# A change to a kernel

A Trainium2 kernel in raw Bass. Each change is traced through the code before it is run; then its result is given, and at the end why.

## The inputs

The reference program's inputs, by name, type and shape:

~~~text
L0_attn_hidden_states: float32 [8, 256, 512]
L0_attn_w_in: float32 [1284, 512]
L0_attn_conv_w: float32 [768, 4]
L0_attn_conv_b: float32 [768]
L0_attn_A_log: float32 [4]
L0_attn_D: float32 [4]
L0_attn_dt_bias: float32 [4]
L0_attn_w_out: float32 [512, 512]
L0_attn_ln1_w: float32 [512]
L0_attn_ln2_w: float32 [512]
L0_attn_gate_w: float32 [1792, 512]
L0_attn_up_w: float32 [1792, 512]
L0_attn_down_w: float32 [512, 1792]
L0_ffn_W_up: float32 [512, 512]
L0_ffn_gate_w: float32 [4, 512]
L0_ffn_expert_bias: float32 [4]
L0_ffn_lora_A: float32 [4, 8, 512]
L0_ffn_lora_B: float32 [4, 512, 8]
~~~

## The kernel

This version passes the check below. Parts that the changes do not touch are left out, as marked.

~~~python
from contextlib import ExitStack
import concourse.bass as bass
from concourse import mybir
F32 = mybir.dt.float32
F16 = mybir.dt.float16
BF16 = mybir.dt.bfloat16
I32 = mybir.dt.int32
ALU = mybir.AluOpType
ACT = mybir.ActivationFunctionType
AX = mybir.AxisListType
P = 128
D = 512
KB = D // P
SEQ = 256
TILES = SEQ // P
GROUPS = 8
H = 4
TAPS = 4
FBLK = 14
XBC = 6
E = 4
# ... lines 22 to 29 stand in the diff
S_LATE = S_MIX + 3 * (FBLK - EARLY)
S_LIN = 52
UNITS = S_LIN + KB
SLOTS = UNITS + SHIFT
# ... lines 34 to 51 left out
    def __init__(self, eng, sem, per, wait=None):
        self.eng, self.sem, self.per, self.wait = eng, sem, per, wait or eng.wait_ge
    def group(self, g):
        self.g, self.k = g, 0
    def __call__(self, ins, wait=True):
# ... lines 57 to 60 left out
    def close(self):
        assert self.k == self.per, (self.sem, self.k)
def build(nc, x, w_in, w_dt, w_out, w_gate, w_up, w_down, w_lin, w_gl, lora_b, cols, rows, ln_rows, out):
# ... lines 64 to 66 left out
    with ctx:
        def sb(name, shape, dt=F32):
            return ctx.enter_context(nc.sbuf_tensor(name, shape, dt))
# ... lines 70 to 72 left out
        def sem(name):
            if name not in made:
                made[name] = ctx.enter_context(nc.semaphore(name))
            return made[name]
        W = sb("weights", [P, SLOTS, 512])
        wo = sb("w_out_t", [P, KB, 512])
        Wh = W[:].bitcast(F16).rearrange("p u (s n) -> p u s n", s=2)
        dt_raw = sb("dt_raw", [P, KB, H])[:]
        dt_w = sb("dt_w", [P, 2, KB, H], F16)
        gl_w = sb("gl_w", [P, 2, KB, E + E * R], F16)
# ... lines 83 to 93 left out
        ones = sb("ones", [P, P])
# ... lines 95 to 101 stand in the diff
        h01 = sb("h01", [P, TILES, D])
        hn = sb("hn", [P, TILES, D])
        ht = sb("ht", [P, 2, KB, SEQ], F16)
        pad = sb("conv_pad", [P, XBC, TAPS - 1 + SEQ])
        xbc = sb("xbc", [P, XBC, SEQ])
        sz = sb("silu_z", [P, H, SEQ])
        tok = sb("tok", [P, 3, P])
# ... lines 109 to 111 left out
        dts = sb("dts", [P, 6, TILES, H])
        a_t = sb("a_t", [P, TILES, H])
        ra = sb("ra", [P, TILES, H, P])
        dec = sb("dec", [P, TILES, H, P])
        w0 = sb("w0", [P, H])
        tdt = hn[:].rearrange("p t (h q) -> p t h q", h=H)
        xw = hn[:, 0].rearrange("p (h q) -> p h q", h=H)
        ce = hn[:, 1].rearrange("p (h q) -> p h q", h=H)
        y = sb("y", [P, H, SEQ])
        ss = sb("sumsq", [P, 2, TILES])
        h2t = sb("h2t", [P, 2, KB, SEQ], F16)
# ... lines 123 to 128 stand in the diff
        h3t = sb("h3t", [P, 2, KB, SEQ], F16)
        gl_raw = h3t[:, 1].rearrange("p k q -> p (k q)").bitcast(F32)[:, 0:KB * (E + E * R)]\
# ... lines 131 to 148 left out
        GU = [ps("gu0"), ps("gu1")]
        ACC = [ps("acc0"), ps("acc1")]
        WA = [ps("wa0"), ps("wa1"), ps("wa2")]
        WC = ps("wc")
        T_IN, T_GATE, T_UP, T_DOWN, T_LIN = range(5)
# ... lines 154 to 169 stand in the diff
        def pieces_of(t):
# ... lines 171 to 221 stand in the diff
            return GU[0] if alone(g) and b == 1 else WC
        def u_bank(g, j):
            return ACC[j] if alone(g) else WC
        split_d, split_p, small_split = sem("split_d"), sem("split_p"), sem("small_split")
        s_piece = [sem(f"piece{n}_loaded") for n in range(len(PIECES))]
        wo_loaded = sem("wo_loaded")
        small_loaded, lora_loaded = sem("small_loaded"), sem("lora_loaded")
        x_loaded, xc_loaded, stored = sem("x_loaded"), sem("xc_loaded"), sem("stored")
        masks_made = sem("masks_made")
        def prev(g, per, k, eng, s):
            if not (isinstance(g, int) and g == 0):
# ... lines 233 to 239 stand in the diff
                step(i + 1, i, i - 1)
            step(None, GROUPS - 1, GROUPS - 2)
            step(None, None, GROUPS - 1)
        @block.sync
        def _(sp):
# ... lines 245 to 277 left out
        def _(pool):
# ... lines 279 to 282 left out
            nc.gpsimd.memset(pad[:, :, 0:TAPS - 1], 0.0).then_inc(masks_made, 1)
            nc.gpsimd.memset(c_half[:, 0:2], -0.5).then_inc(masks_made, 1)
            nc.gpsimd.memset(c_half[:, 2:4], -1.0).then_inc(masks_made, 1)
            pool.wait_ge(masks_made, 7)
            nc.gpsimd.affine_select(out=ident[:], in_=ident[:], compare_op=ALU.not_equal, fill=1.0, base=0,
                                    pattern=[[-1, P]], channel_multiplier=1).then_inc(masks_made, 1)
            nc.gpsimd.affine_select(out=tri[:], in_=tri[:], compare_op=ALU.is_ge, fill=0.0, base=0,
                                    pattern=[[1, P]], channel_multiplier=-1).then_inc(masks_made, 1)
            nc.gpsimd.affine_select(out=below[:], in_=below[:], compare_op=ALU.is_gt, fill=0.0, base=0,
                                    pattern=[[-1, P]], channel_multiplier=1).then_inc(masks_made, 1)
            pool.wait_ge(masks_made, 10)
# ... lines 294 to 315 stand in the diff
                chain(nc.gpsimd.tensor_scalar(dst, var, factor, shift, ALU.mult, ALU.add))
                nc.gpsimd.tensor_tensor(dst, dst, c_half[:, 0:TILES], ALU.pow).then_inc(ready, 1)
            def a_norm(g):
                wait_apart(sem("stats_a_ready"), g + 1)
                inv_std(chain_a, s_a[:, 1], mv_a[:, :, 1], 1.0 + EPS, EPS * EPS, sem("rstd2_a_ready"))
                inv_std(chain_a, s_a[:, 0], mv_a[:, :, 1], 1.0, EPS, sem("rstd_a_ready"))
            def a_scan_in(g):
# ... lines 323 to 329 left out
            def a_tdt(g):
                for j in range(TILES):
                    nc.gpsimd.tensor_tensor(tdt[:, j], tri[:].unsqueeze(1).broadcast_to([P, H, P]),
                                            dts[:, 4, j].unsqueeze(2).broadcast_to([P, H, P]), ALU.mult)\
                        .then_inc(sem("tdt_ready"), 1)
            def a_xd(g):
                prev(g, 2, 2, pool, sem("o_ps_ready"))
                wait_apart(sem("xbc_ready"), g * 3 + 1)
                for h in range(H):
                    nc.gpsimd.tensor_scalar(y[:, h], xbc[:, 0], rowt[:, 4 + h:5 + h], None, ALU.mult)\
                        .then_inc(sem("xd_ready"), 1)
            def a_xw(g):
# ... lines 342 to 353 stand in the diff
                inv_std(chain_a, ss[:, 1], ss[:, 0], 1.0 / D, EPS, sem("rms_ready"))
# ... lines 355 to 363 left out
            def step(a, b, c):
                if a is not None:
                    chain_a.group(a)
                if c is not None:
# ... lines 368 to 393 stand in the diff
                if a is not None:
                    a_ce(a)
# ... lines 396 to 398 left out
                if a is not None:
                    a_rms(a)
                    chain_a.close()
# ... lines 402 to 407 stand in the diff
            chain_a = Chain(eng, sem("act_a"), 2)
# ... lines 409 to 430 stand in the diff
                    prev(g, 2, 2, eng, sem("z_ps_ready"))
                    nc.scalar.activation(ht[:, 0, 2 * b:2 * b + 2].rearrange("p k s -> p (k s)"),
                                         WA[b][:], ACT.Copy).then_inc(sem("ht_hi"), 1)
            XB_BANK = [2, 0, 1]
            def a_conv(g, b):
# ... lines 436 to 440 left out
                    prev(g, 1, 1, eng, sem("ce_ready"))
                    prev(g, 4, 4, eng, sem("xd_ready"))
                for m in range(2):
                    c = 2 * b + m
                    nc.scalar.activation(xbc[:, c], src[:, m * SEQ:(m + 1) * SEQ], ACT.Identity,
                                         bias=conv_b[:, c:c + 1],
                                         scale=cw[:, c * TAPS + TAPS - 1:c * TAPS + TAPS])\
                        .then_inc(sem("tap_ready"), 1)
                nc.scalar.activation(pad[:, 2 * b:2 * b + 2, TAPS - 1:],
                                     src[:].rearrange("p (m s) -> p m s", m=2), ACT.Copy)\
                    .then_inc(sem("pad_ready"), 1)
            def a_silu(g, b):
                eng.wait_ge(sem("conv_ready"), g * XBC + 2 * b + 2)
                nc.scalar.activation(xbc[:, 2 * b:2 * b + 2], xbc[:, 2 * b:2 * b + 2], ACT.Silu)\
                    .then_inc(sem("xbc_ready"), 1)
# ... lines 456 to 462 stand in the diff
                chain_a(nc.scalar.activation(dts[:, 1], dts[:, 0], ACT.Abs))
                chain_a(nc.scalar.activation(dts[:, 2], dts[:, 1], ACT.Exp, scale=-1.0))
                nc.scalar.activation(dts[:, 3], dts[:, 2], ACT.Ln, bias=1.0).then_inc(sem("log_ready"), 1)
            def a_tok(g):
                eng.wait_ge(sem("tok_ps_ready"), g + 1)
                prev(g, 2, 2, eng, sem("y_ps_ready"))
                nc.scalar.activation(tok[:].rearrange("p m s -> p (m s)"), WA[2][:, 0:3 * P], ACT.Copy)\
                    .then_inc(sem("tok_ready"), 1)
            def a_exp(g, n):
# ... lines 472 to 485 stand in the diff
                if j == 0:
                    prev(g, 2, 2, eng, sem("h2t_ps_ready"))
                nc.scalar.activation(hn[:, j], h01[:, j], ACT.Square, accum_out=ss[:, 0, j:j + 1])\
                    .then_inc(sem("sumsq_ready"), 1)
            def a_t2(g):
                for b in range(2):
                    eng.wait_ge(sem("h2t_ps_ready"), g * 2 + b + 1)
                    prev(g, FBLK, FBLK, eng, sem("gu_ready"))
                    nc.scalar.activation(h2t[:, 0, 2 * b:2 * b + 2].rearrange("p k s -> p (k s)"),
                                         WA[1 + b][:], ACT.Copy).then_inc(sem("h2t_hi"), 1)
# ... lines 496 to 522 left out
            def c_u(g, j):
                eng.wait_ge(sem("u_ps_ready"), g * 2 + j + 1)
                nc.scalar.activation(h3[:, j], u_bank(g, j)[:], ACT.Copy, scale=inv_lin).then_inc(sem("u_ready"), 1)
# ... lines 526 to 532 left out
                    8: lambda g: c_u(g, 0), 9: lambda g: c_u(g, 1)}
# ... lines 534 to 544 stand in the diff
                    if a is not None and f in A_AT:
                        A_AT[f](a)
                    if c is not None and f in C_AT:
# ... lines 548 to 553 stand in the diff
            setup = Chain(dve, sem("dve_setup"), 0)
            setup.group(0)
# ... lines 556 to 558 left out
            chain_a = Chain(dve, sem("dve_a"), 20, wait_apart)
            chain_c = Chain(dve, sem("dve_c"), 19, wait_apart)
            def ln_row(n):
# ... lines 562 to 571 left out
            def prep_norms(n):
# ... lines 573 to 575 left out
                nc.vector.tensor_tensor_reduce(
# ... lines 577 to 580 left out
                    .then_inc(sem("gram_read"), 1)
                dve.wait_ge(sem("gram_read"), m + 1)
            def small_max(raw, col):
                m = norms[:, col:col + 1]
                setup(nc.vector.tensor_reduce(m, raw, AX.XY, ALU.max, apply_absolute_value=True))
# ... lines 586 to 594 stand in the diff
                for t in range(t0, t1):
                    nc.vector.tensor_scalar(square[:, (t - t0) * P:(t - t0 + 1) * P], ident[:], big[:, t:t + 1],
# ... lines 597 to 603 stand in the diff
                setup(nc.vector.tensor_scalar(m, m, TINY_SQ, BF_SLACK, ALU.max, ALU.mult))
                setup(nc.vector.tensor_single_scalar(m.bitcast(I32), m.bitcast(I32), 24, ALU.logical_shift_right))
                setup(nc.vector.tensor_scalar(m.bitcast(I32), m.bitcast(I32), -1, EXP_TOP, ALU.mult, ALU.add))
# ... lines 607 to 612 stand in the diff
                    setup(nc.vector.tensor_scalar(cw[:], conv_w, inv_in, None, ALU.mult))
# ... lines 614 to 620 stand in the diff
                    setup(nc.vector.tensor_scalar(up_to_act, act_scale, inv_up, None, ALU.mult))
                if c == 2:
# ... lines 623 to 634 stand in the diff
                setup(nc.vector.tensor_tensor(lora_rest, lora_raw, lora_1[:], ALU.subtract))
                setup(nc.vector.tensor_copy(lora_2[0:n], lora_rest[0:n]))
                setup(nc.vector.tensor_tensor(lora_2[0:n], lora_rest[0:n], lora_2[0:n], ALU.subtract))
                setup(nc.vector.tensor_copy(lora_2[n:2 * n], lora_raw[n:2 * n]))
# ... lines 639 to 664 stand in the diff
                chain(nc.vector.bn_aggr(mv[:, 0], st[:, 0]), wait=False)
                nc.vector.bn_aggr(mv[:, 1], st[:, 1]).then_inc(done, 1)
            def a_stats(g):
                dve.wait_ge(x_loaded, g * 16 + 16)
                prev(g, 1, 1, dve, sem("rstd_a_ready"))
                stats(chain_a, xa, stats_a, mv_a, sem("stats_a_ready"))
            def a_center(g):
# ... lines 672 to 693 left out
                                            ALU.subtract).then_inc(sem("ht_ready"), 1)
            def a_conv(g, b):
                dve.wait_ge(sem("pad_ready"), g * 3 + b + 1)
# ... lines 697 to 703 left out
                            ins.then_inc(sem("conv_ready"), 1)
# ... lines 705 to 709 left out
                        dve.wait_ge(sem("conv_part"), g * 6 + b * 2 + k + 1)
# ... lines 711 to 717 stand in the diff
                dve.wait_ge(sem("log_ready"), g + 1)
                v, e, log, t, s = dts[:, 0], dts[:, 2], dts[:, 3], dts[:, 1], dts[:, 5]
# ... lines 720 to 731 left out
            def flat(t):
                return t.rearrange("p h q -> p (h q)")
            def a_dec(g, j):
                dve.wait_ge(sem("exp_ready"), g * 3 + j + 1)
# ... lines 736 to 742 left out
            def a_att(g, j):
                dve.wait_ge(sem("att_ps_ready"), g * 2 + j + 1)
                nc.vector.tensor_tensor(flat(dec[:, j]), flat(dec[:, j]), WA[[2, 1][j]][:], ALU.mult)\
                    .then_inc(sem("attw_ready"), 1)
# ... lines 747 to 749 left out
                dve.wait_ge(sem("sz_ready"), g * 2 + 2)
# ... lines 751 to 755 left out
            def a_h1(g, j):
                dve.wait_ge(sem("o_ps_ready"), g * 2 + j + 1)
                nc.vector.tensor_tensor(h01[:, j], WA[[2, 0][j]][:], h01[:, j], ALU.add)\
                    .then_inc(sem("h1_ready"), 1)
            def a_h2(g, j):
                dve.wait_ge(sem("rms_ready"), g + 1)
                nc.vector.scalar_tensor_tensor(hn[:, j], h01[:, j], ss[:, 1, j:j + 1], lnt[:, 1],
                                               ALU.mult, ALU.mult).then_inc(sem("h2_ready"), 1)
# ... lines 764 to 856 left out
            A_AT = {1: lambda g: a_t1(g), 2: lambda g: a_conv(g, 0), 3: lambda g: (a_conv(g, 1), a_dtv(g)),
# ... lines 858 to 860 left out
                    12: lambda g: (a_h2(g, 0), a_h2(g, 1))}
            C_AT = {1: lambda g: c_x1(g), 2: lambda g: c_stats2(g), 3: lambda g: c_h3(g), 4: lambda g: c_t3(g, 0),
# ... lines 863 to 885 stand in the diff
                    if f == 0:
                        if a is not None and not (isinstance(a, int) and a == 0):
# ... lines 888 to 898 left out
                if b is not None:
# ... lines 900 to 905 stand in the diff
            def mm(dst, left, right, start, stop):
                return nc.tensor.matmul(dst, left, right, start=start, stop=stop)
            PAIRS = [(0, 0), (0, 1), (1, 0)]
            def split_product(dst, lefts, rights, start=True, stop=True):
                todo = [(lf[a], rt[b]) for lf, rt in zip(lefts, rights) for a, b in PAIRS]
                for n, (lf, rt) in enumerate(todo):
                    last = mm(dst, lf, rt, start and n == 0, stop and n == len(todo) - 1)
                return last
            def weight(u, k):
                return [Wh[:, u, s, k * P:(k + 1) * P] for s in range(2)]
            def tokens(t, k, j=None):
                q = slice(0, SEQ) if j is None else slice(j * P, j * P + P)
                return [t[:, s, k, q] for s in range(2)]
            def transposed(src, bank, b, ready):
                for k in range(2):
                    for j in range(TILES):
# ... lines 922 to 939 stand in the diff
                        last = mm(gram_bank(n)[:, (u - a) * P:(u - a + 1) * P], v, v, k == 0, k == KB - 1)
                last.then_inc(sem("gram_ready"), 1)
            def spread(c):
                t0, t1 = CHAINS[c]
                pe.wait_ge(sem("diag_ready"), t1)
                mm(WC[:, 0:(t1 - t0) * P], ones[:], square[:, 0:(t1 - t0) * P], True, True)\
                    .then_inc(sem("spread_ready"), 1)
            def a_t1(g):
# ... lines 948 to 953 left out
            def channels(g, units, bank, ready):
                for m, u in enumerate(units):
                    if isinstance(g, int) and g == 0:
                        wait_split(pe, [u])
                    last = split_product(bank[:, m * SEQ:(m + 1) * SEQ], [weight(u, k) for k in range(KB)],
                                         [tokens(ht, k) for k in range(KB)])
                last.then_inc(ready, 1)
            def a_in(g, b):
                pe.wait_ge(sem("ht_ready"), g * 2 + 2)
                if b == 0:
# ... lines 964 to 979 stand in the diff
                for n, (c, j) in enumerate([(0, 0), (0, 1), (1, 0)]):
                    last = nc.tensor.transpose(WA[2][:, n * P:(n + 1) * P], xbc[:, c, j * P:(j + 1) * P], ident[:])
                last.then_inc(sem("tok_ps_ready"), 1)
            def flat(t):
# ... lines 984 to 990 stand in the diff
                mm(WA[[0, 1, 0][n]][:], (below if n < TILES else ones)[:], flat(ra[:, min(n, 1)]), True, True)\
                    .then_inc(sem("dec_ps_ready"), 1)
            def a_att(g, j):
                if j == 0:
                    pe.wait_ge(sem("tok_ready"), g + 1)
                    pe.wait_ge(sem("xbc_ready"), g * 3 + 3)
                else:
                    pe.wait_ge(sem("exp_ready"), g * 3 + 2)
                q = slice(j * P, j * P + P)
                mm(WA[[2, 1][j]][:], xbc[:, 1, q], xbc[:, 2:6, q], True, True)\
                    .then_inc(sem("att_ps_ready"), 1)
# ... lines 1002 to 1010 stand in the diff
                    pe.wait_ge(sem("attw_ready"), g * 2 + 2)
                    pe.wait_ge(sem("state_ready"), g + 1)
# ... lines 1013 to 1019 stand in the diff
# ... lines 1020 to 1022 left out
                for k in range(KB):
                    last = mm(bank[:], y[:, k, j * P:(j + 1) * P], wo[:, k], k == 0, k == KB - 1)
                last.then_inc(sem("o_ps_ready"), 1)
            def a_t2(g):
# ... lines 1027 to 1109 left out
            A_AT = {1: lambda g: a_t1(g), 2: lambda g: a_in(g, 0), 3: lambda g: (a_in(g, 1), a_in(g, 2), a_dt(g)),
# ... lines 1111 to 1113 left out
                    10: lambda g: a_o(g, 0), 11: lambda g: a_o(g, 1), 13: lambda g: a_t2(g)}
# ... lines 1115 to 1129 stand in the diff
                        pe.wait_ge(sem("lora_split"), 2)
# ... lines 1131 to 1136 left out
                    if c is not None and f in C_AT:
# ... lines 1138 to 1143 stand in the diff
    return f % RING
# ... lines 1145 to 1182 left out
~~~

## The check

Each version is built for the chip and then run in the instruction-level simulator with its race detector on. The run must end, and the outputs must be finite and agree with the reference within bounds. A version can fail by a data race, a semaphore race, a deadlock, NaN or inf, wrong values, a read of memory that it has not written, or a refusal by the build. The simulator fills memory that was never written with NaN and refuses most reads of bytes that still belong to an earlier tile. The race detector takes semaphore waits and drains, with what follows from them, as order. Queue order serves between TensorE's matmuls and transposes, except in the row-tile case below; on another engine it does not order a compute instruction's write after an earlier compute instruction's read, whatever the distance. It also counts as data races, when nothing orders them, two engines on one PSUM bank and 32-partition quadrant, reads included; two matmuls from different row tiles of one tiling mode into one bank and quadrant; and two Pool instructions in which different Q7 cores both read or both write the same 16 partitions, the cores being counted from each operand's start partition. A wait on an engine's compute instruction covers its earlier compute instructions. Most reads of SBUF or PSUM bytes last written under another tensor's name are refused, padding included.

## Change 1, to the kernel above

~~~diff
--- before.py
+++ after.py
@@ -22,8 +22,8 @@
 R = 8
 EPS = 1e-5
 SHIFT = 4
-EARLY = 6
-AHEAD = 2
+EARLY = 3
+AHEAD = 1
 S_GU = 10
 S_DOWN = S_GU + 2 * EARLY
 S_MIX = S_DOWN + AHEAD
@@ -95,7 +95,7 @@
         sv = sb("scale_v", [P, 5])
         iv = sb("scale_inv", [P, 5])
         big = sb("biggest", [P, 5])
-        norms = sb("norms", [P, 20])
+        norms = sb("norms", [P, 21])
         bound = sb("bound", [P, 10])
         c_half = sb("minus_half", [P, 4])
         xa = sb("xa", [P, TILES, D])
@@ -123,6 +123,8 @@
         h1b = sb("h1b", [P, TILES, D])
         sg = sb("sg", [P, 2, SEQ])
         act = sb("act", [P, 4, 2, SEQ], F16)
+        first_xw, first_ce = [act[:, 2 * m:2 * m + 2].rearrange("p r s q -> p (r s q)").bitcast(F32)
+                              .rearrange("p (h q) -> p h q", h=H) for m in range(2)]
         mlp = W[:, UNITS:UNITS + TILES]
         x1 = W[:, UNITS + TILES:SLOTS]
         h3 = sb("h3", [P, TILES, D])
@@ -154,16 +156,16 @@
         inv_in, inv_gate, inv_up, inv_down_w, inv_lin = [iv[:, t:t + 1] for t in range(5)]
         inv_dt, inv_gl = inv_in, inv_lin
         CHAINS = [(T_IN, T_GATE), (T_GATE, T_DOWN), (T_DOWN, T_LIN + 1)]
-        NORM_COLS = [(0, 6), (6, 10), (10, 14), (14, 18), (18, 20)]
-        DT_COL, GL_COL = 5, 19
+        NORM_COLS = [(0, 6), (6, 10), (10, 14), (14, 19), (19, 21)]
+        DT_COL, GL_COL = 5, 20
         act_scale = bound[:, 0:1]
         up_to_act = bound[:, 1:2]
         inv_down = bound[:, 2:3]
         ln_scale = bound[:, 4:6]
-        FS = [(0, 4), (4, EARLY), (EARLY, 10), (10, FBLK)]
+        FS = [(0, EARLY), (EARLY, 7), (7, 11), (11, FBLK)]
         PIECES = [(T_IN, a, a + 2) for a in range(0, 10, 2)]
         PIECES += [(t, a, b) for a, b in FS for t in (T_GATE, T_UP)]
-        PIECES += [(T_DOWN, a, b) for a, b in ((0, AHEAD), (AHEAD, 6), (6, 10), (10, FBLK))]
+        PIECES += [(T_DOWN, a, b) for a, b in ((0, AHEAD), (AHEAD, 5), (5, 9), (9, 12), (12, FBLK))]
         PIECES += [(T_LIN, 0, KB)]
         SOURCE = {T_IN: w_in, T_GATE: w_gate, T_UP: w_up, T_DOWN: w_down, T_LIN: w_lin}
         SLOT = {T_IN: lambda u: u, T_GATE: s_gate, T_UP: s_up, T_DOWN: s_down, T_LIN: lambda k: S_LIN + k}
@@ -171,51 +173,42 @@
             return [n for n, p in enumerate(PIECES) if p[0] == t]
         def raw_of(n):
             t, a, b = PIECES[n]
-            first, step = SLOT[t](a) + SHIFT, SLOT[t](a + 1) - SLOT[t](a)
+            first, step = SLOT[t](a) + SHIFT, SLOT[t](a + 1) - SLOT[t](a) if b > a + 1 else 1
             return W[:, first:first + step * (b - a - 1) + 1:step]
         def norm_col(n):
             t = PIECES[n][0]
             return NORM_COLS[t][0] + pieces_of(t).index(n)
-        in_order = {}
-        def at(step, f, *jobs):
-            in_order.setdefault((step, f), []).extend(jobs)
-        def grams(t, *ns):
-            return [("gram", t, pieces_of(t)[n]) for n in ns]
-        def split(t, *us):
-            return ("split", t, [SLOT[t](u) for u in us])
-        at(0, 0, *grams(T_IN, 0, 1, 2))
-        at(0, 2, *grams(T_IN, 3, 4), ("diag", 0, None), ("scale", 0, None), split(T_IN, 0, 1, 2, 3, 4, 5))
-        at(0, 3, ("small", T_IN, None), split(T_IN, 6, 7, 8, 9))
-        at(0, 4, *grams(T_GATE, 0), *grams(T_UP, 0), *grams(T_GATE, 1), *grams(T_UP, 1))
-        at(0, 5, *grams(T_GATE, 2), *grams(T_UP, 2))
-        at(0, 6, *grams(T_GATE, 3), *grams(T_UP, 3), ("diag", 1, None), ("scale", 1, None))
-        for f in range(EARLY):
-            at(0, 6 + f, split(T_GATE, f), split(T_UP, f))
-        at(0, 11, *grams(T_DOWN, 0, 1, 2))
-        at(0, 12, *grams(T_DOWN, 3), *grams(T_LIN, 0), ("diag", 2, None))
-        at(0, 13, ("scale", 2, None), split(T_DOWN, 0, 1))
-        for f in range(FBLK - EARLY):
-            at(1, f, split(T_GATE, f + EARLY), split(T_UP, f + EARLY), split(T_DOWN, f + AHEAD))
-        at(1, 8, split(T_DOWN, 10, 11))
-        at(1, 9, split(T_DOWN, 12, 13))
-        at(1, 10, split(T_LIN, 0, 1))
-        at(1, 11, split(T_LIN, 2, 3))
-        at(1, 12, ("small", T_LIN, None))
-        at(1, 13, ("lora", None, None))
-        order = [u for key in sorted(in_order) for kind, _, us in in_order[key] if kind == "split" for u in us]
-        assert order == list(range(UNITS))
-        path = {u: "p" if 6 <= u < S_GU or u >= S_GU and u % 3 == 2 else "d" for u in order}
+        IN, GATE, UP, DOWN, LIN = [pieces_of(t) for t in range(5)]
+        def slots(t, *us):
+            return [SLOT[t](u) for u in us]
+        later = {f: [(T_GATE, slots(T_GATE, f + EARLY)), (T_UP, slots(T_UP, f + EARLY)),
+                     (T_DOWN, slots(T_DOWN, f + AHEAD))] for f in range(FBLK - EARLY)}
+        later[11] = [(T_DOWN, slots(T_DOWN, 12, 13))]
+        later[12] = [(T_LIN, slots(T_LIN, 0, 1, 2, 3))]
+        order = list(range(UNITS))
+        path = {u: "p" if 6 <= u < S_GU or u in slots(T_UP, *range(1, FBLK)) else "d" for u in order}
+        by_pool = [u for u in order if path[u] == "p"]
         rank = {u: sum(path[v] == path[u] for v in order[:u]) for u in order}
-        gram_order = [n for key in sorted(in_order) for kind, _, n in in_order[key] if kind == "gram"]
-        assert sorted(gram_order) == list(range(len(PIECES)))
+        gram_order = IN + [n for m in range(4) for n in (GATE[m], UP[m])] + DOWN + LIN
         chain_of = {t: c for c, (a, b) in enumerate(CHAINS) for t in range(a, b)}
+        matrix_of = {SLOT[t](u): t for t, a, b in PIECES for u in range(a, b)}
         def wait_split(eng, units):
             for p, s in (("d", split_d), ("p", split_p)):
                 n = max([rank[u] + 1 for u in units if path[u] == p], default=0)
                 if n:
                     eng.wait_ge(s, n)
         def gram_bank(n):
-            return (GU + ACC)[gram_order.index(n) % 4]
+            return ACC[gram_order.index(n) % 2]
+        def head(g):
+            return isinstance(g, int) and g == 0
+        def z_bank(g, b):
+            return GU[b] if head(g) else WA[b]
+        def dt_bank(g):
+            return WC if head(g) else WA[2]
+        def xw_of(g):
+            return first_xw if head(g) else xw
+        def ce_of(g):
+            return first_ce if head(g) else ce
         def alone(g):
             return isinstance(g, int) and g == GROUPS - 1
         def h3t_bank(g, b):
@@ -233,7 +226,6 @@
                 eng.wait_ge(s, g * per - per + k)
         block = ctx.enter_context(nc.Block())
         def steps(eng, step):
-            step(0, None, None)
             step(1, 0, None)
             step(2, 1, 0)
             with eng.Fori(2, GROUPS - 1) as i:
@@ -294,22 +286,20 @@
             def wait_apart(s, value):
                 pool.wait_ge(s, value)
                 pool.sem_inc(sem("pool_waited"), 1)
-            def prepare(step, f):
-                for kind, t, what in in_order.get((step, f), []):
-                    units = [u for u in what if path[u] == "p"] if kind == "split" else []
-                    def lo(u):
-                        pool.wait_ge(sem("hi_done"), u + 1)
-                        nc.gpsimd.tensor_tensor(Wh[:, u, 1], W[:, u + SHIFT], Wh[:, u, 0], ALU.subtract)\
-                            .then_inc(split_p, 1)
-                    for m, u in enumerate(units):
-                        if m == 0:
-                            pool.wait_ge(sem("scale_ready"), chain_of[t] + 1)
-                        nc.gpsimd.tensor_scalar(W[:, u + SHIFT], W[:, u + SHIFT], sv[:, t:t + 1], None, ALU.mult)\
-                            .then_inc(sem("scaled_p"), 1)
-                        if m:
-                            lo(units[m - 1])
-                    if units:
-                        lo(units[-1])
+            def scaled(u):
+                t = matrix_of[u]
+                pool.wait_ge(sem("scale_ready"), chain_of[t] + 1)
+                nc.gpsimd.tensor_scalar(W[:, u + SHIFT], W[:, u + SHIFT], sv[:, t:t + 1], None, ALU.mult)\
+                    .then_inc(sem("scaled_p"), 1)
+            def rest(u):
+                pool.wait_ge(sem("hi_done"), u + 1)
+                nc.gpsimd.tensor_tensor(Wh[:, u, 1], W[:, u + SHIFT], Wh[:, u, 0], ALU.subtract)\
+                    .then_inc(split_p, 1)
+            def prepare(*fs):
+                for u in [u for f in fs for _, us in later.get(f, []) for u in us if path[u] == "p"]:
+                    if rank[u] + 1 < len(by_pool):
+                        scaled(by_pool[rank[u] + 1])
+                    rest(u)
             chain_a = Chain(pool, sem("pool_a"), 3, wait_apart)
             chain_c = Chain(pool, sem("pool_c"), 3, wait_apart)
             def inv_std(chain, dst, var, factor, shift, ready):
@@ -342,12 +332,14 @@
                 pool.wait_ge(sem("w0_ready"), g + 1)
                 pool.wait_ge(sem("tok_ready"), g + 1)
                 prev(g, 2, 2, pool, sem("y_ps_ready"))
-                nc.gpsimd.tensor_tensor(xw[:], tok[:, 0].unsqueeze(1).broadcast_to([P, H, P]),
+                nc.gpsimd.tensor_tensor(xw_of(g), tok[:, 0].unsqueeze(1).broadcast_to([P, H, P]),
                                         w0[:].unsqueeze(2).broadcast_to([P, H, P]), ALU.mult)\
                     .then_inc(sem("xw_ready"), 1)
             def a_ce(g):
                 pool.wait_ge(sem("exp_ready"), g * 3 + 3)
-                nc.gpsimd.tensor_tensor(ce[:], ce[:], xbc[:, 2:6, P:SEQ], ALU.mult)\
+                if head(g):
+                    pool.wait_ge(sem("xbc_ready"), g * 3 + 3)
+                nc.gpsimd.tensor_tensor(ce_of(g), ce_of(g), xbc[:, 2:6, P:SEQ], ALU.mult)\
                     .then_inc(sem("ce_ready"), 1)
             def a_rms(g):
                 wait_apart(sem("sumsq_ready"), g * 2 + 2)
@@ -368,26 +360,22 @@
                     chain_c.group(c)
                 if a is not None:
                     a_norm(a)
-                if isinstance(a, int) and a == 0:
-                    prepare(0, 0)
                 if c is not None:
                     norm_c(c, 1, 1.0)
                     norm_c(c, 2, ACT_SCALE)
                 if b is not None:
                     b_copy(b)
                 def prepare_at(*blocks):
-                    for f in blocks if isinstance(a, int) and a <= 1 else []:
-                        prepare(a, f)
-                if isinstance(a, int) and a == 1:
-                    prepare(1, 0)
-                prepare_at(1, 2, 3)
+                    if isinstance(a, int) and a == 1:
+                        prepare(*blocks)
+                prepare_at(0, 1, 2)
                 if a is not None:
                     a_xd(a)
-                prepare_at(4, 5)
+                prepare_at(3, 4)
                 if a is not None:
                     a_scan_in(a)
                     a_tdt(a)
-                prepare_at(6, 7)
+                prepare_at(5, 6, 7)
                 if a is not None:
                     a_xw(a)
                 prepare_at(8)
@@ -402,6 +390,31 @@
                 prepare_at(12, 13)
                 if c is not None:
                     chain_c.close()
+            def first():
+                chain_a.group(0)
+                a_norm(0)
+                scaled(6)
+                scaled(7)
+                rest(6)
+                scaled(8)
+                rest(7)
+                scaled(9)
+                rest(8)
+                rest(9)
+                a_scan_in(0)
+                a_tdt(0)
+                a_xd(0)
+                a_xw(0)
+                a_ce(0)
+                a_rms(0)
+                chain_a.close()
+                u1, u2 = slots(T_UP, 1, 2)
+                scaled(u1)
+                scaled(u2)
+                rest(u1)
+                scaled(by_pool[rank[u2] + 1])
+                rest(u2)
+            first()
             steps(pool, step)
         @block.scalar
         def _(eng):
@@ -409,22 +422,27 @@
             def prep_a():
                 eng.wait_ge(small_loaded, 64)
                 nc.scalar.activation(neg_a[:], rowt[:, 0:4], ACT.Exp).then_inc(sem("exp_a_log"), 1)
-            def prepare(step, f):
-                for kind, t, what in in_order.get((step, f), []):
-                    if kind == "small":
-                        raw, w = (dt_raw, dt_w) if t == T_IN else (gl_raw, gl_w)
-                        eng.wait_ge(sem("small_scaled"), 1 + (t == T_LIN))
-                        nc.scalar.activation(w[:, 0], raw, ACT.Copy).then_inc(sem("small_hi"), 1)
-                    for u in what if kind == "split" else []:
-                        if u >= SHIFT:
-                            wait_split(eng, [u - SHIFT])
-                        if path[u] == "p":
-                            eng.wait_ge(sem("scaled_p"), rank[u] + 1)
-                            nc.scalar.activation(Wh[:, u, 0], W[:, u + SHIFT], ACT.Copy).then_inc(sem("hi_done"), 1)
-                        else:
-                            eng.wait_ge(sem("scale_ready"), chain_of[t] + 1)
-                            nc.scalar.activation(Wh[:, u, 0], W[:, u + SHIFT], ACT.Copy, scale=sv[:, t:t + 1])\
-                                .then_inc(sem("hi_done"), 1)
+            def small_hi(t):
+                raw, w = (dt_raw, dt_w) if t == T_IN else (gl_raw, gl_w)
+                eng.wait_ge(sem("small_scaled"), 1 + (t == T_LIN))
+                nc.scalar.activation(w[:, 0], raw, ACT.Copy).then_inc(sem("small_hi"), 1)
+            def upper_halves(units):
+                for u in units:
+                    t = matrix_of[u]
+                    if u >= SHIFT:
+                        wait_split(eng, [u - SHIFT])
+                    if path[u] == "p":
+                        eng.wait_ge(sem("scaled_p"), rank[u] + 1)
+                        nc.scalar.activation(Wh[:, u, 0], W[:, u + SHIFT], ACT.Copy).then_inc(sem("hi_done"), 1)
+                    else:
+                        eng.wait_ge(sem("scale_ready"), chain_of[t] + 1)
+                        nc.scalar.activation(Wh[:, u, 0], W[:, u + SHIFT], ACT.Copy, scale=sv[:, t:t + 1])\
+                            .then_inc(sem("hi_done"), 1)
+            def prepare(f):
+                for t, units in later.get(f, []):
+                    upper_halves(units)
+                if f == 12:
+                    small_hi(T_LIN)
             def a_t1(g):
                 for b in range(2):
                     eng.wait_ge(sem("ht_ps_ready"), g * 2 + b + 1)
@@ -456,7 +474,7 @@
             def a_z(g, b):
                 eng.wait_ge(sem("z_ps_ready"), g * 2 + b + 1)
                 prev(g, 2, 2, eng, sem("y_ready"))
-                nc.scalar.activation(sz[:, 2 * b:2 * b + 2], WA[b][:].rearrange("p (m s) -> p m s", m=2),
+                nc.scalar.activation(sz[:, 2 * b:2 * b + 2], z_bank(g, b)[:].rearrange("p (m s) -> p m s", m=2),
                                      ACT.Silu, scale=inv_in).then_inc(sem("sz_ready"), 1)
             def a_dt(g):
                 eng.wait_ge(sem("dtv_ready"), g + 1)
@@ -472,14 +490,14 @@
                 eng.wait_ge(sem("dec_ps_ready"), g * 3 + n + 1)
                 if n == 0:
                     prev(g, 2, 2, eng, sem("y_ps_ready"))
-                if n == 2:
+                if n == 2 and not head(g):
                     eng.wait_ge(sem("decdt_ready"), g * 2 + 2)
-                dst = dec[:, n] if n < TILES else ce[:]
+                dst = dec[:, n] if n < TILES else ce_of(g)
                 nc.scalar.activation(dst.rearrange("p h q -> p (h q)"), WA[[0, 1, 0][n]][:], ACT.Exp)\
                     .then_inc(sem("exp_ready"), 1)
             def a_state(g):
                 eng.wait_ge(sem("st_ps_ready"), g + 1)
-                nc.scalar.activation(xw[:].rearrange("p h q -> p (h q)"), WA[2][:], ACT.Copy)\
+                nc.scalar.activation(xw_of(g).rearrange("p h q -> p (h q)"), WA[2][:], ACT.Copy)\
                     .then_inc(sem("state_ready"), 1)
             def a_sumsq(g, j):
                 eng.wait_ge(sem("h1_ready"), g * 2 + j + 1)
@@ -534,11 +552,9 @@
             def step(a, b, c):
                 if a is not None:
                     chain_a.group(a)
-                if isinstance(a, int) and a == 0:
-                    prep_a()
                 for f in range(FBLK):
-                    if isinstance(a, int) and a <= 1:
-                        prepare(a, f)
+                    if isinstance(a, int) and a == 1:
+                        prepare(f)
                     if b is not None:
                         b_silu(b, f)
                         b_hi(b, f)
@@ -548,6 +564,34 @@
                         C_AT[f](c)
                 if a is not None:
                     chain_a.close()
+            def first():
+                chain_a.group(0)
+                prep_a()
+                a_t1(0)
+                small_hi(T_IN)
+                upper_halves(range(0, 9))
+                a_conv(0, 0)
+                upper_halves([9])
+                a_dt(0)
+                a_silu(0, 0)
+                a_conv(0, 1)
+                a_conv(0, 2)
+                a_tok(0)
+                a_exp(0, 0)
+                a_exp(0, 1)
+                a_exp(0, 2)
+                a_silu(0, 1)
+                a_silu(0, 2)
+                a_z(0, 0)
+                a_z(0, 1)
+                a_state(0)
+                a_sumsq(0, 0)
+                a_sumsq(0, 1)
+                upper_halves(range(S_GU, S_GU + 3))
+                a_t2(0)
+                upper_halves(range(S_GU + 3, S_MIX))
+                chain_a.close()
+            first()
             steps(eng, step)
         @block.vector
         def _(dve):
@@ -586,9 +630,6 @@
                 setup(nc.vector.tensor_tensor(m, m, m, ALU.mult))
             def prep_diag(c):
                 t0, t1 = CHAINS[c]
-                if c == 2:
-                    dve.wait_ge(lora_loaded, 32)
-                    small_max(gl_raw, GL_COL)
                 for t in range(t0, t1):
                     a, b = NORM_COLS[t]
                     setup(nc.vector.tensor_reduce(big[:, t:t + 1], norms[:, a:b], AX.X, ALU.max))
@@ -597,7 +638,7 @@
                                             None, ALU.mult).then_inc(sem("diag_ready"), 1)
             def prep_scale(c):
                 t0, t1 = CHAINS[c]
-                m, s, r = big[:, t0:t1], sv[:, t0:t1], iv[:, t0:t1]
+                m, s = big[:, t0:t1], sv[:, t0:t1]
                 dve.wait_ge(sem("spread_ready"), c + 1)
                 setup(nc.vector.tensor_reduce(m, WC[:, 0:(t1 - t0) * P].rearrange("p (t n) -> p t n", n=P),
                                               AX.X, ALU.max))
@@ -607,6 +648,9 @@
                 nc.vector.tensor_single_scalar(s.bitcast(I32), m.bitcast(I32), 23, ALU.logical_shift_left)\
                     .then_inc(sem("scale_ready"), 1)
                 dve.wait_ge(sem("scale_ready"), c + 1)
+            def prep_inverse(c):
+                t0, t1 = CHAINS[c]
+                s, r = sv[:, t0:t1], iv[:, t0:t1]
                 setup(nc.vector.reciprocal(r, s))
                 if c == 0:
                     setup(nc.vector.tensor_scalar(r, r, inv_ln[0], None, ALU.mult))
@@ -614,7 +658,6 @@
                     dve.wait_ge(sem("exp_a_log"), 1)
                     setup(nc.vector.tensor_scalar(neg_a[:], neg_a[:], -1.0, None, ALU.mult))
                 if c == 1:
-                    ln_row(1)
                     setup(nc.vector.tensor_scalar(r, r, inv_ln[1], None, ALU.mult))
                     setup(nc.vector.tensor_scalar(act_scale, inv_gate, inv_up, 2.0 ** 45, ALU.mult, ALU.mult))
                     setup(nc.vector.reciprocal(act_scale, act_scale))
@@ -623,12 +666,14 @@
                     setup(nc.vector.tensor_scalar(inv_lin, inv_lin, 1.0 / ACT_SCALE, None, ALU.mult))
                     setup(nc.vector.reciprocal(inv_down, act_scale))
                     setup(nc.vector.tensor_scalar(inv_down, inv_down, inv_down_w, None, ALU.mult))
-            def prep_small(t):
+            def prep_small(t, part):
                 raw, w, n = (dt_raw, dt_w, 0) if t == T_IN else (gl_raw, gl_w, 1)
-                nc.vector.tensor_scalar(raw, raw, sv[:, t:t + 1], None, ALU.mult)\
-                    .then_inc(sem("small_scaled"), 1)
-                dve.wait_ge(sem("small_hi"), 1 + n)
-                nc.vector.tensor_tensor(w[:, 1], raw, w[:, 0], ALU.subtract).then_inc(small_split, 1)
+                if part == 0:
+                    nc.vector.tensor_scalar(raw, raw, sv[:, t:t + 1], None, ALU.mult)\
+                        .then_inc(sem("small_scaled"), 1)
+                else:
+                    dve.wait_ge(sem("small_hi"), 1 + n)
+                    nc.vector.tensor_tensor(w[:, 1], raw, w[:, 0], ALU.subtract).then_inc(small_split, 1)
             def prep_lora():
                 n = E * R
                 setup(nc.vector.tensor_copy(lora_1[:], lora_raw))
@@ -639,26 +684,21 @@
                 for m in (1, 3):
                     nc.vector.tensor_copy(lora_1[m * n:(m + 1) * n], lora_rest[m * n:(m + 1) * n])\
                         .then_inc(sem("lora_split"), 1)
-            def prep_split(t, units):
+            def lower_halves(units):
                 for u in units:
+                    t = matrix_of[u]
                     if path[u] == "d":
                         dve.wait_ge(sem("hi_done"), u + 1)
                         nc.vector.scalar_tensor_tensor(Wh[:, u, 1], W[:, u + SHIFT], sv[:, t:t + 1], Wh[:, u, 0],
                                                        ALU.mult, ALU.subtract).then_inc(split_d, 1)
-            def prepare(step, f):
-                for kind, t, what in in_order.get((step, f), []):
-                    if kind == "gram":
-                        prep_norms(what)
-                    elif kind == "diag":
-                        prep_diag(t)
-                    elif kind == "scale":
-                        prep_scale(t)
-                    elif kind == "small":
-                        prep_small(t)
-                    elif kind == "lora":
-                        prep_lora()
-                    else:
-                        prep_split(t, what)
+            def prepare(f):
+                for t, units in later.get(f, []):
+                    lower_halves(units)
+                if f == 12:
+                    prep_small(T_LIN, 0)
+                    prep_small(T_LIN, 1)
+                if f == 13:
+                    prep_lora()
             def stats(chain, src, st, mv, done):
                 for j in range(TILES):
                     chain(nc.vector.bn_stats(st[:, j], src[:, j]), wait=j == TILES - 1)
@@ -711,7 +751,7 @@
             def a_dtv(g):
                 dve.wait_ge(sem("dt_ps_ready"), g + 1)
                 nc.vector.scalar_tensor_tensor(
-                    dts[:, 0], WA[2][:, 0:TILES * H].rearrange("p (t h) -> p t h", h=H), inv_dt,
+                    dts[:, 0], dt_bank(g)[:, 0:TILES * H].rearrange("p (t h) -> p t h", h=H), inv_dt,
                     rowt[:, 8:12].unsqueeze(1).broadcast_to([P, TILES, H]), ALU.mult, ALU.add)\
                     .then_inc(sem("dtv_ready"), 1)
             def a_dt(g):
@@ -863,23 +903,14 @@
                     5: lambda g: c_t3(g, 1), 6: lambda g: c_route(g), 9: lambda g: c_stats3(g),
                     10: lambda g: c_out(g)}
             def step(a, b, c):
-                if isinstance(a, int) and a == 0:
-                    dve.wait_ge(masks_made, 10)
-                    chain_a.group(0)
-                    a_stats(0)
-                    dve.wait_ge(small_loaded, 64)
-                    ln_row(0)
-                    a_center(0)
-                    a_norm(0)
-                    small_max(dt_raw, DT_COL)
                 if c is not None:
                     chain_c.group(c)
                 if a is not None and not (isinstance(a, int) and a == 0):
                     chain_a.group(a)
                     a_stats(a)
                 for f in range(FBLK):
-                    if isinstance(a, int) and a <= 1:
-                        prepare(a, f)
+                    if isinstance(a, int) and a == 1:
+                        prepare(f)
                     if b is not None:
                         b_prod(b, f)
                         b_lo(b, f)
@@ -900,6 +931,62 @@
                     b_mlp(b)
                 if c is not None:
                     chain_c.close()
+            def norms_of(*ns):
+                for n in ns:
+                    prep_norms(n)
+            def first():
+                dve.wait_ge(masks_made, 10)
+                chain_a.group(0)
+                a_stats(0)
+                dve.wait_ge(small_loaded, 64)
+                ln_row(0)
+                a_center(0)
+                a_norm(0)
+                small_max(dt_raw, DT_COL)
+                norms_of(*IN[0:3])
+                a_t1(0)
+                norms_of(*IN[3:])
+                prep_diag(0)
+                prep_scale(0)
+                prep_small(T_IN, 0)
+                prep_inverse(0)
+                prep_small(T_IN, 1)
+                lower_halves(range(0, 6))
+                a_dtv(0)
+                a_conv(0, 0)
+                a_dt(0)
+                a_conv(0, 1)
+                a_conv(0, 2)
+                norms_of(GATE[0], UP[0])
+                a_dec(0, 0)
+                a_dec(0, 1)
+                a_att(0, 0)
+                a_att(0, 1)
+                norms_of(GATE[1], UP[1])
+                a_y(0, 0)
+                a_h0(0)
+                a_y(0, 1)
+                norms_of(GATE[2], UP[2])
+                ln_row(1)
+                a_h1(0, 0)
+                norms_of(GATE[3], UP[3])
+                prep_diag(1)
+                a_h1(0, 1)
+                prep_scale(1)
+                dve.wait_ge(lora_loaded, 32)
+                small_max(gl_raw, GL_COL)
+                norms_of(*DOWN, *LIN)
+                lower_halves(range(S_GU, S_GU + 3))
+                a_h2(0, 0)
+                a_h2(0, 1)
+                prep_diag(2)
+                prep_inverse(1)
+                a_t2(0)
+                prep_scale(2)
+                prep_inverse(2)
+                lower_halves(range(S_GU + 3, S_MIX))
+                chain_a.close()
+            first()
             steps(dve, step)
         @block.tensor
         def _(pe):
@@ -922,18 +1009,12 @@
                         last = nc.tensor.transpose(bank[:, k * SEQ + j * P:k * SEQ + (j + 1) * P],
                                                    src[:, j, (2 * b + k) * P:(2 * b + k + 1) * P], ident[:])
                 last.then_inc(ready, 1)
-            def prepare(step, f):
-                for kind, t, n in in_order.get((step, f), []):
-                    if kind == "gram":
-                        gram(n)
-                    if kind == "diag":
-                        spread(t)
             def gram(n):
                 t, a, b = PIECES[n]
                 m = gram_order.index(n)
                 pe.wait_ge(s_piece[n], 16)
-                if m >= 4:
-                    pe.wait_ge(sem("gram_read"), m - 3)
+                if m >= 2:
+                    pe.wait_ge(sem("gram_read"), m - 1)
                 for u in range(a, b):
                     for k in range(KB):
                         v = upper(W[:, SLOT[t](u) + SHIFT])[:, k * P:(k + 1) * P]
@@ -964,16 +1045,19 @@
                     prev(g, 2, 2, pe, sem("h2t_ready"))
                 channels(g, (2 * b, 2 * b + 1), WA[[2, 0, 1][b]], sem("xbc_ps_ready"))
             def a_dt(g):
-                pe.wait_ge(sem("pad_ready"), g * 3 + 1)
-                if isinstance(g, int) and g == 0:
+                if head(g):
+                    pe.wait_ge(sem("ht_ready"), 2)
                     pe.wait_ge(small_split, 1)
+                else:
+                    pe.wait_ge(sem("pad_ready"), g * 3 + 1)
                 for j in range(TILES):
-                    last = split_product(WA[2][:, j * H:(j + 1) * H], [tokens(ht, k, j) for k in range(KB)],
+                    last = split_product(dt_bank(g)[:, j * H:(j + 1) * H], [tokens(ht, k, j) for k in range(KB)],
                                          [[dt_w[:, s, k] for s in range(2)] for k in range(KB)])
                 last.then_inc(sem("dt_ps_ready"), 1)
             def a_z(g, b):
-                pe.wait_ge(sem("pad_ready"), g * 3 + 2 + b)
-                channels(g, (6 + 2 * b, 7 + 2 * b), WA[b], sem("z_ps_ready"))
+                if not head(g):
+                    pe.wait_ge(sem("pad_ready"), g * 3 + 2 + b)
+                channels(g, (6 + 2 * b, 7 + 2 * b), z_bank(g, b), sem("z_ps_ready"))
             def a_tok(g):
                 pe.wait_ge(sem("xbc_ready"), g * 3 + 1)
                 pe.wait_ge(sem("dtv_ready"), g + 1)
@@ -984,7 +1068,10 @@
                 return t.rearrange("p h q -> p (h q)")
             def a_dec(g, n):
                 if n < TILES:
-                    pe.wait_ge(sem("sz_ready"), g * 2 + n + 1)
+                    if head(g):
+                        pe.wait_ge(sem("pad_ready"), 2 + n)
+                    else:
+                        pe.wait_ge(sem("sz_ready"), g * 2 + n + 1)
                     pe.wait_ge(sem("ra_ready"), g * 2 + n + 1)
                 else:
                     pe.wait_ge(sem("exp_ready"), g * 3 + 1)
@@ -1002,9 +1089,11 @@
             def a_state(g):
                 pe.wait_ge(sem("attw_ready"), g * 2 + 1)
                 pe.wait_ge(sem("xw_ready"), g + 1)
-                mm(WA[2][:], tok[:, 2], flat(xw[:]), True, True).then_inc(sem("st_ps_ready"), 1)
+                mm(WA[2][:], tok[:, 2], flat(xw_of(g)), True, True).then_inc(sem("st_ps_ready"), 1)
             def a_y(g, j):
                 if j == 0:
+                    if head(g):
+                        pe.wait_ge(sem("attw_ready"), 1)
                     pe.wait_ge(sem("exp_ready"), g * 3 + 3)
                     mm(WA[0][:], tok[:, 0], flat(dec[:, 0]), True, True).then_inc(sem("y_ps_ready"), 1)
                 else:
@@ -1013,7 +1102,7 @@
                     pe.wait_ge(sem("ce_ready"), g + 1)
                     mm(WA[1][:], tok[:, 1], flat(dec[:, 1]), True, False)
                     for h in range(H):
-                        last = mm(WA[1][:, h * P:(h + 1) * P], xw[:, h], ce[:, h], False, h == H - 1)
+                        last = mm(WA[1][:, h * P:(h + 1) * P], xw_of(g)[:, h], ce_of(g)[:, h], False, h == H - 1)
                     last.then_inc(sem("y_ps_ready"), 1)
             def a_o(g, j):
                 pe.wait_ge(sem("y_ready"), g * 2 + j + 1)
@@ -1115,15 +1204,9 @@
             C_AT = {4: lambda g: c_t3(g, 0), 5: lambda g: c_t3(g, 1), 6: lambda g: c_logits(g),
                     7: lambda g: c_zt(g), 8: lambda g: c_u(g, 0), 9: lambda g: c_u(g, 1)}
             def step(a, b, c):
-                if isinstance(a, int) and a == 0:
-                    pe.wait_ge(masks_made, 10)
                 for f in range(FBLK):
-                    if isinstance(a, int) and a <= 1:
-                        prepare(a, f)
                     if isinstance(b, int) and b == 0 and f == 0:
                         pe.wait_ge(sem("gram_read"), len(PIECES))
-                    if isinstance(a, int) and a == 0 and f == 10:
-                        pe.wait_ge(wo_loaded, 16)
                     if isinstance(c, int) and c == 0 and f == 4:
                         wait_split(pe, range(S_LIN, UNITS))
                         pe.wait_ge(small_split, 2)
@@ -1138,6 +1221,42 @@
                         C_AT[f](c)
                 if b is not None:
                     b_down(b, FBLK - 1)
+            def grams(*ns):
+                for n in ns:
+                    gram(n)
+            def first():
+                pe.wait_ge(masks_made, 10)
+                grams(*IN[0:3])
+                a_t1(0)
+                grams(*IN[3:])
+                spread(0)
+                a_dt(0)
+                a_in(0, 0)
+                a_in(0, 1)
+                a_in(0, 2)
+                grams(GATE[0], UP[0])
+                a_z(0, 0)
+                a_tok(0)
+                a_dec(0, 0)
+                a_dec(0, 1)
+                a_dec(0, 2)
+                a_z(0, 1)
+                a_att(0, 0)
+                a_att(0, 1)
+                grams(GATE[1], UP[1])
+                a_y(0, 0)
+                a_state(0)
+                grams(GATE[2], UP[2])
+                a_y(0, 1)
+                pe.wait_ge(wo_loaded, 16)
+                a_o(0, 0)
+                grams(GATE[3], UP[3])
+                spread(1)
+                a_o(0, 1)
+                grams(*DOWN, *LIN)
+                a_t2(0)
+                spread(2)
+            first()
             steps(pe, step)
 RING = 4
 def slot(f):
~~~

### Trace

1. Diff inventory.
- Constants: EARLY 3, AHEAD 1; `norms` gets 21 columns; pieces are re-cut.
- `first_xw` and `first_ce` are views of `act`.
- `in_order` gives way to `later`, `path`, `by_pool` and `matrix_of`.
- `gram_bank` uses ACC only. Group 0 moves z to GU, dt to WC, and xw/ce to `act`.
- `step(0, None, None)` is replaced by `first()` on Pool, Scalar, Vector and Tensor.
- Waits: `a_exp(0,2)` loses `decdt_ready`; `a_ce`, `a_dt`, `a_z`, `a_dec` and `a_y` get head variants.
- `prep_scale` is split from `prep_inverse`, and `prep_small` gets parts.

2. Slots. S_GU=10, S_DOWN=16, S_MIX=17, S_LATE=17+33=50, S_LIN=52. The `later` lists for f=0..10 are printed as GATE f+3, UP f+3, DOWN f+1. With the mixed triples implied by S_LATE, these are 17+3f, 18+3f and 19+3f, up to 49. DOWN 12,13 take 50,51 and LIN takes 52..55. Scalar's calls `range(0,9)`, 9, 10..12, 13..16, then `later`, give 0..55 ascending, so `hi_done >= u+1` means unit u. The `s_*` functions are left out.

3. Pieces. IN 5, GATE/UP 8, DOWN 5, LIN 1 make 19. Columns: IN 0..4 plus dt 5, GATE 6..9, UP 10..13, DOWN 14..18, LIN 19 plus gl 20. Every column is filled and 21 fit. The largest gram is 4 units x 128 = 512 fp32, one bank. DOWN (0,1) takes step 1, a single slot. DOWN (9,12) stays in the mixed slots and (12,14) in the late ones, so each stride is regular.

4. Gram banks. Gram m writes ACC[m%2] after `gram_read >= m-1`, so grams 0..m-2 have been read. Gram 9 (GATE[2]) on Tensor wants 8 and gram 10 wants 9; Vector has done IN (5), GATE/UP[0] (7) and GATE/UP[1] (9) before `a_y(0,0)`. Gram 12 wants 11, met by `norms_of(GATE[2], UP[2])` before `a_h1(0,0)`. No cycle. Block 0 then waits for `gram_read` 19.

5. WC. `spread(0)` writes and `prep_scale(0)` reads. `a_dt(0)` writes after `small_split >= 1`, a later Vector instruction. `a_dtv` reads, and `spread(1)` waits for `diag_ready` 3, issued after it. `spread(2)` waits for 5, after `prep_scale(1)`. Each write follows the previous read.

6. GU. Scalar reads z there. Tensor's first block-0 gate comes after `a_o`, whose `y_ready` needs Vector's `sz_ready >= 2`. That orders the reuse.

7. WA in group 0.
- `a_dec(0,0)` overwrites WA[0], which held xbc block 1: `pad_ready >= 2`. `a_dec(0,1)` overwrites WA[1]: `pad_ready >= 3`. Removing the `sz_ready` wait is right, since z is no longer there.
- `a_dec(0,2)` waits for `exp_ready` 1.
- `a_att(0,0)` in WA[2] follows `tok_ready`, `a_att(0,1)` in WA[1] follows `exp_ready` 2.
- `a_y(0,0)` in WA[0] follows `exp_ready` 3, `a_state` in WA[2] follows `attw_ready` 1, `a_y(0,1)` follows `attw_ready` 2. All banks are released.

8. `act` views. `act[:, 0:2]` is 2x2x256 fp16 = 512 fp32 = 4x128, and `act[:, 2:4]` likewise. Writers come first: Pool `a_xw` before `xw_ready`, Scalar `a_state` before `state_ready`, Scalar exp before Pool's `a_ce`. Scalar's first block write of `act` follows `a_sumsq`, which waited for `h1_ready`, hence `o_ps_ready`, `y_ready` and the y matmuls. The name is the same, so no foreign read.

9. `a_ce(0)` reads `xbc[:, 2:6]`, but silu 1 and 2 now follow exp 2. Is it early? The added `xbc_ready >= 3` answers that.

10. Does the dropped `decdt_ready` wait matter? Its old purpose was ce overlapping tdt in `hn`; `first_ce` does not overlap. It also gave order to `a_y(0,0)` reading `dec[:, 0]`, and the new `attw_ready >= 1` restores that.
Another effect: Vector issues `a_dec(0,0)`, `a_dec(0,1)`, `a_att(0,0)`, `a_att(0,1)` with no gram work between, and `a_att` reads the `dec` that `a_dec` wrote. `att_ps_ready` carries no `decdt_ready`. The Trainium skill's VectorE page says that the per-instruction DRAIN does not make a same-engine read-after-write safe, but that a semaphore or one intervening Vector instruction removed the stale read in its measurement. For each j another Vector instruction lies between (`a_dec(0,1)` for j=0, `a_att(0,0)` for j=1). Whether `a_dec` waits on itself stands in lines 736 to 742, left out. No fault shown, but this is the thinnest place.

11. Other Vector chains. `a_h0` to `a_h1` has `norms_of(GATE[2], UP[2])` between, and `dve.wait_ge(sem("gram_read"), m + 1)` is a self-wait covering all earlier instructions.

12. Start-up cycle. Scalar unit 8 wants `scaled_p` 3: Pool does scaled 6, 7, rest(6) on `hi_done` 7, scaled 8. Unit 9 wants scaled 9, after rest(7) on `hi_done` 8. Units 4..9 want splits 0..5, which Vector makes before `a_dtv`. `a_conv(0,0)` and `a_dt` follow; Pool's `a_scan_in` follows rest(9). The chain moves.

13. Middle cycle. exp 2 needs `dec_ps_ready` 3, which needs `exp_ready` 1. silu 1,2 then release att, and z(0,1) precedes att on Tensor with units 8,9 split. Vector's `a_y` needs `sz_ready` 2, after the silus. Nothing waits backwards.

14. End. Vector h2 needs `rms_ready`; Pool's `a_rms` precedes `scaled(13)`. Tensor `a_t2`, then Scalar `a_t2`, Vector `a_t2`, `spread(2)`, `prep_scale(2)`, `scale_ready` 3, upper 16. Pool scales 13, 15, 18 with rest 13, 15. by_pool = 6,7,8,9,13,15,18,... matches `rank`.

15. Could `inv_gate` be read early, since units 10..12 are split before `prep_inverse(1)`? Vector's `a_t2(0)` comes after it and completes `h2t`, which the block-0 gate product needs. `inv_in` and `cw` are set before `lower_halves(range(0, 6))`, which `a_in` awaits. Both are ordered.

16. Step 1. DOWN slot 19+3(k+1) waits for UP slot 18+3k, so Scalar at f needs Pool's rest of f-1; formerly it trailed by two. Scalar f=6 needs rest(33), behind Pool's `a_scan_in(1)` and `a_tdt(1)`; f=9 needs f=8, behind `a_xw(1)`. A cycle arises if their producers on Scalar or Vector stand that late. The tables are left out; Vector's `a_dtv` stands at 3 and Tensor's o at 10, which leaves the inputs room. LIN raw in slots 56..59 is consumed at f=12, before `b_mlp` writes 56,57.

17. Weighing: banks, counts and aliases close. Open are the unseen step-1 table positions and the `dec` chain on Vector. The riskiest new access is group 0's xw/ce in `act`, closed by `a_sumsq` waiting for `h1_ready`; `a_y`'s new `attw_ready` closes the dropped wait. The forecast is a pass, with a data race the likeliest alternative.

Verdict before the run: it passes the check (chance of passing: 66 in 100).

### Result

The version passed the check. It also gave the right result on a Trainium2 chip.

## Why change 1 passed

A near version failed with a data race:

~~~text
RaceCondition: Single-core race (core 0)
READ(xbc) without proper synchronization with prior op WRITE(xbc) which is Activation instruction #32, but this READ is only synchronized with Activation instructions through #31.
Prior Instruction I-557 : ACT Activation wait:S[conv_ready]>=4 out=[dt.float32@xbc_set+512:[[1536, 128], [1, 512]]] in=[dt.float32@xbc_set+512:[[1536, 128], [1, 512]], 0, 1, 0] func=ActivationFunctionType.Silu  update:S[xbc_ready]++1
[cut]
~~~

From that version to this one:

~~~diff
--- before.py
+++ after.py
@@ -338,4 +338,6 @@
             def a_ce(g):
                 pool.wait_ge(sem("exp_ready"), g * 3 + 3)
+                if head(g):
+                    pool.wait_ge(sem("xbc_ready"), g * 3 + 3)
                 nc.gpsimd.tensor_tensor(ce_of(g), ce_of(g), xbc[:, 2:6, P:SEQ], ALU.mult)\
                     .then_inc(sem("ce_ready"), 1)
@@ -1091,4 +1093,6 @@
             def a_y(g, j):
                 if j == 0:
+                    if head(g):
+                        pe.wait_ge(sem("attw_ready"), 1)
                     pe.wait_ge(sem("exp_ready"), g * 3 + 3)
                     mm(WA[0][:], tok[:, 0], flat(dec[:, 0]), True, True).then_inc(sem("y_ps_ready"), 1)
~~~

It holds because group 0 got its own waits where `first()` reorders Scalar. There the order is `a_exp(0, 2)`, `a_silu(0, 1)`, `a_silu(0, 2)`. Pool's `a_ce` reads `xbc[:, 2:6, P:SEQ]`, and `exp_ready >= 3` covers Scalar only through the third exp. The closing line is `pool.wait_ge(sem("xbc_ready"), g * 3 + 3)`.

The near version lacked it. Its message names I-557, Activation #32: a Silu waiting for `conv_ready` 4, writing 512 elements from `xbc_set+512`. That is `a_silu(0, 1)`, channels 2 and 3. The reader was synchronized only through #31, which fits the third exp. The reader is not named; likely it is `a_ce`, since Tensor's `a_att(0, 0)` already waits for `xbc_ready` 3. The rule, from the check and the message: a wait on an engine's compute instruction covers its earlier compute instructions, never the next.

The other added wait, `attw_ready >= 1`, keeps `a_y(0, 0)` from reading `dec[:, 0]` before Vector's `a_att(0, 0)` rewrites it. In `first()` that product precedes `a_state`, which carries the same wait. A version lacking only this line was not run.

In later groups `a_ce` has only `exp_ready`. Its protection there is likely the silus' earlier place in Scalar's table, which is left out.

The trace in hindsight. The forecast was right. Step 9 decided it: the silus now follow the third exp, and `xbc_ready >= 3` covers them. Step 10 found the other added wait. Its words that `decdt_ready` "also gave order" to the read of `dec[:, 0]` are unsupported: in `first()` Vector issues `a_att(0, 0)`, the last writer, after both `a_dec` calls, and the line that increments `decdt_ready` and the earlier Vector table are left out. Step 17 repeats the link where it says that `attw_ready` closes the dropped wait.

Recounting found no wrong number: 19 pieces, 21 columns, 56 units, gram and split ranks all agree. Step 17 ranked the `act` views as riskiest, while the near run broke at `xbc`. Steps 2, 6, 10, 11 and 16 lean on left-out lines. The pass settles the doubts of steps 10 and 16 for the simulator, and the correct chip result is what was seen there.

To carry over. When one group's instructions are reordered on an engine, list each reader elsewhere that waits on a count from that engine, and check that every producer it needs is still issued no later than the instruction that gives that count, or has its own wait.
